# Reordering of the per-pass preparation schedule in the Mamba layer loop

A Trainium2 kernel in raw Bass, reviewed for correctness before it was run.

## The reference

~~~python
import numpy as np
import jax
import jax.numpy as jnp
def _softmax(x, axis=-1):
    return jax.nn.softmax(x, axis=axis)
def _gelu(x):
    return jax.nn.gelu(x, approximate=True)
def _silu(x):
    return jax.nn.silu(x)
def _sigmoid(x):
    return jax.nn.sigmoid(x)
def _layernorm(x, axis=-1, eps=1e-05):
    m = jnp.mean(x, axis=axis, keepdims=True)
    v = jnp.var(x, axis=axis, keepdims=True)
    return (x - m) / jnp.sqrt(v + eps)
def _scatter_add(tgt, idx, src, axis=0):
    return tgt.at[idx].add(src)
def _segment_sum(src, seg, n):
    return jax.ops.segment_sum(src, seg, n)
kernel_name = 'mk_recurrent_d2_jaxref_r8_7bc5c5'
def setup_inputs(seed: int=0):
    np.random.seed(seed)
    _w = jnp.asarray
    def _L0_attn_setup():
        import jax, jax.numpy as jnp
        import numpy as np
        import math
        DIM = 128
        NUM_HEADS = 16
        HEAD_DIM = DIM // NUM_HEADS
        MAX_BIAS = 8.0
        SCALE = HEAD_DIM ** (-0.5)
        def _alibi_slopes(n):
            def pow2(n):
                start = 2.0 ** (-2.0 ** (-(math.log2(n) - 3)))
                return [start * start ** i for i in range(n)]
            if math.log2(n).is_integer():
                return pow2(n)
            c = 2 ** math.floor(math.log2(n))
            return pow2(c) + _alibi_slopes(2 * c)[0::2][:n - c]
        def _rotate_half(t):
            t1, t2 = jnp.split(t, 2, axis=-1)
            return jnp.concatenate([-t2, t1], axis=-1)
        key = jax.random.key(seed)
        k1, k2, k3, k4 = jax.random.split(key, 4)
        B, N, C = (2, 256, DIM)
        x = jax.random.normal(k1, (B, N, C), dtype=jnp.float32)
        qkv_w = jax.random.normal(k2, (3 * C, C), dtype=jnp.float32) * C ** (-0.5)
        proj_w = jax.random.normal(k3, (C, C), dtype=jnp.float32) * C ** (-0.5)
        proj_b = jax.random.normal(k4, (C,), dtype=jnp.float32) * 0.01
        slopes = jnp.asarray(np.array(_alibi_slopes(NUM_HEADS), dtype=np.float32))
        return {'x': x, 'qkv_w': qkv_w, 'proj_w': proj_w, 'proj_b': proj_b, 'slopes': slopes}
    _L0_attn_in = _L0_attn_setup()
    def _L0_ffn_setup():
        import jax, jax.numpy as jnp
        import numpy as np
        DIM = 128
        HIDDEN = 384
        SCALE = 1.0 / 127.0
        def _dequant(w_int, dtype):
            return w_int.astype(dtype) * jnp.asarray(SCALE, dtype)
        key = jax.random.key(seed)
        k_x, k_g, k_u, k_d = jax.random.split(key, 4)
        x = jax.random.normal(k_x, (4, 256, DIM), dtype=jnp.float32)
        w_gate = jax.random.randint(k_g, (HIDDEN, DIM), -127, 128, dtype=jnp.int32)
        w_up = jax.random.randint(k_u, (HIDDEN, DIM), -127, 128, dtype=jnp.int32)
        w_down = jax.random.randint(k_d, (DIM, HIDDEN), -127, 128, dtype=jnp.int32)
        return {'x': x, 'w_gate': w_gate, 'w_up': w_up, 'w_down': w_down}
    _L0_ffn_in = _L0_ffn_setup()
    def _L1_attn_setup():
        import jax, jax.numpy as jnp
        import numpy as np
        DIM = 128
        DEPTH = 4
        D_STATE = 16
        D_CONV = 4
        D_INNER = 2 * DIM
        DT_RANK = (DIM + 15) // 16
        B_SZ, L = (4, 256)
        def _selective_scan(u, delta, A, Bm, Cm, D):
            def step(h, inp):
                u_t, d_t, b_t, c_t = inp
                dA = jnp.exp(d_t[:, :, None] * A)
                h = dA * h + (d_t * u_t)[:, :, None] * b_t[:, None, :]
                y = jnp.einsum('bds,bs->bd', h, c_t)
                return (h, y)
            h0 = jnp.zeros((u.shape[0], u.shape[2], A.shape[1]), u.dtype)
            xs = (u.transpose(1, 0, 2), delta.transpose(1, 0, 2), Bm.transpose(1, 0, 2), Cm.transpose(1, 0, 2))
            _, ys = jax.lax.scan(step, h0, xs)
            return ys.transpose(1, 0, 2) + u * D
        def _mamba_layer(x, in_w, cw, cb, xp_w, dtw, dtb, A_log, D, ow):
            xz = jnp.einsum('bld,ed->ble', x, in_w)
            xi, z = jnp.split(xz, 2, axis=-1)
            xc = jax.lax.conv_general_dilated(xi.transpose(0, 2, 1), cw[:, None, :], window_strides=(1,), padding=[(D_CONV - 1, 0)], feature_group_count=D_INNER, dimension_numbers=('NCH', 'OIH', 'NCH'))
            xc = jax.nn.silu(xc.transpose(0, 2, 1) + cb)
            dbc = jnp.einsum('bld,ed->ble', xc, xp_w)
            dt, Bm, Cm = jnp.split(dbc, [DT_RANK, DT_RANK + D_STATE], axis=-1)
            delta = jax.nn.softplus(jnp.einsum('blr,dr->bld', dt, dtw) + dtb)
            A = -jnp.exp(A_log)
            y = _selective_scan(xc, delta, A, Bm, Cm, D)
            y = y * jax.nn.silu(z)
            return jnp.einsum('bld,od->blo', y, ow)
        key = jax.random.key(seed)
        ks = jax.random.split(key, 10)
        s = 0.02
        x = jax.random.normal(ks[0], (B_SZ, L, DIM), jnp.float32)
        in_proj_w = jax.random.normal(ks[1], (DEPTH, 2 * D_INNER, DIM), jnp.float32) * s
        conv_w = jax.random.normal(ks[2], (DEPTH, D_INNER, D_CONV), jnp.float32) * 0.2
        conv_b = jnp.zeros((DEPTH, D_INNER), jnp.float32)
        x_proj_w = jax.random.normal(ks[3], (DEPTH, DT_RANK + 2 * D_STATE, D_INNER), jnp.float32) * s
        dt_proj_w = jax.random.normal(ks[4], (DEPTH, D_INNER, DT_RANK), jnp.float32) * s
        dt_proj_b = jnp.full((DEPTH, D_INNER), float(np.log(np.expm1(0.01))), jnp.float32)
        A_log = jnp.broadcast_to(jnp.log(jnp.arange(1, D_STATE + 1, dtype=jnp.float32)), (D_INNER, D_STATE))
        A_log = jnp.broadcast_to(A_log, (DEPTH, D_INNER, D_STATE))
        D = jnp.ones((DEPTH, D_INNER), jnp.float32)
        out_proj_w = jax.random.normal(ks[5], (DEPTH, DIM, D_INNER), jnp.float32) * s
        return {'x': x, 'in_proj_w': in_proj_w, 'conv_w': conv_w, 'conv_b': conv_b, 'x_proj_w': x_proj_w, 'dt_proj_w': dt_proj_w, 'dt_proj_b': dt_proj_b, 'A_log': A_log, 'D': D, 'out_proj_w': out_proj_w}
    _L1_attn_in = _L1_attn_setup()
    def _L1_ffn_setup():
        import jax, jax.numpy as jnp
        import numpy as np
        D_MODEL = 128
        D_FF = 512
        NUM_M = 2
        E_ROUTER = 8 * NUM_M - 1
        D_FF_R = D_FF // NUM_M
        TOP_K = NUM_M * 2 - 1
        B, T = (2, 256)
        def _expert_stack(x, W1, b1, W2, b2):
            h = jax.nn.gelu(jnp.einsum('btd,edf->ebtf', x, W1) + b1[:, None, None, :], approximate=False)
            return jnp.einsum('ebtf,efd->ebtd', h, W2) + b2[:, None, None, :]
        key = jax.random.key(seed)
        ks = jax.random.split(key, 12)
        s = lambda fan_in: 1.0 / np.sqrt(fan_in)
        x = jax.random.normal(ks[0], (B, T, D_MODEL), dtype=jnp.float32)
        sW1 = jax.random.uniform(ks[1], (1, D_MODEL, D_FF), jnp.float32, -s(D_MODEL), s(D_MODEL))
        sb1 = jax.random.uniform(ks[2], (1, D_FF), jnp.float32, -s(D_MODEL), s(D_MODEL))
        sW2 = jax.random.uniform(ks[3], (1, D_FF, D_MODEL), jnp.float32, -s(D_FF), s(D_FF))
        sb2 = jax.random.uniform(ks[4], (1, D_MODEL), jnp.float32, -s(D_FF), s(D_FF))
        rW1 = jax.random.uniform(ks[5], (E_ROUTER, D_MODEL, D_FF_R), jnp.float32, -s(D_MODEL), s(D_MODEL))
        rb1 = jax.random.uniform(ks[6], (E_ROUTER, D_FF_R), jnp.float32, -s(D_MODEL), s(D_MODEL))
        rW2 = jax.random.uniform(ks[7], (E_ROUTER, D_FF_R, D_MODEL), jnp.float32, -s(D_FF_R), s(D_FF_R))
        rb2 = jax.random.uniform(ks[8], (E_ROUTER, D_MODEL), jnp.float32, -s(D_FF_R), s(D_FF_R))
        gW = jax.random.uniform(ks[9], (D_MODEL, E_ROUTER), jnp.float32, -s(D_MODEL), s(D_MODEL))
        gb = jax.random.uniform(ks[10], (E_ROUTER,), jnp.float32, -s(D_MODEL), s(D_MODEL))
        return {'x': x, 'sW1': sW1, 'sb1': sb1, 'sW2': sW2, 'sb2': sb2, 'rW1': rW1, 'rb1': rb1, 'rW2': rW2, 'rb2': rb2, 'gW': gW, 'gb': gb}
    _L1_ffn_in = _L1_ffn_setup()
    _d = {'L0_attn_x': _L0_attn_in['x'], 'L0_attn_qkv_w': _L0_attn_in['qkv_w'], 'L0_attn_proj_w': _L0_attn_in['proj_w'], 'L0_attn_proj_b': _L0_attn_in['proj_b'], 'L0_attn_slopes': _L0_attn_in['slopes'], 'L0_ffn_w_gate': _L0_ffn_in['w_gate'], 'L0_ffn_w_up': _L0_ffn_in['w_up'], 'L0_ffn_w_down': _L0_ffn_in['w_down'], 'L1_attn_in_proj_w': _L1_attn_in['in_proj_w'], 'L1_attn_conv_w': _L1_attn_in['conv_w'], 'L1_attn_conv_b': _L1_attn_in['conv_b'], 'L1_attn_x_proj_w': _L1_attn_in['x_proj_w'], 'L1_attn_dt_proj_w': _L1_attn_in['dt_proj_w'], 'L1_attn_dt_proj_b': _L1_attn_in['dt_proj_b'], 'L1_attn_A_log': _L1_attn_in['A_log'], 'L1_attn_D': _L1_attn_in['D'], 'L1_attn_out_proj_w': _L1_attn_in['out_proj_w'], 'L1_ffn_sW1': _L1_ffn_in['sW1'], 'L1_ffn_sb1': _L1_ffn_in['sb1'], 'L1_ffn_sW2': _L1_ffn_in['sW2'], 'L1_ffn_sb2': _L1_ffn_in['sb2'], 'L1_ffn_rW1': _L1_ffn_in['rW1'], 'L1_ffn_rb1': _L1_ffn_in['rb1'], 'L1_ffn_rW2': _L1_ffn_in['rW2'], 'L1_ffn_rb2': _L1_ffn_in['rb2'], 'L1_ffn_gW': _L1_ffn_in['gW'], 'L1_ffn_gb': _L1_ffn_in['gb']}
    _x0 = _d['L0_attn_x']
    _d['L0_attn_x'] = jax.random.normal(jax.random.fold_in(jax.random.key(seed), 1), (2, 1024, 128), dtype=_x0.dtype)
    del _x0
    return _d
def reference(L0_attn_x, L0_attn_qkv_w, L0_attn_proj_w, L0_attn_proj_b, L0_attn_slopes, L0_ffn_w_gate, L0_ffn_w_up, L0_ffn_w_down, L1_attn_in_proj_w, L1_attn_conv_w, L1_attn_conv_b, L1_attn_x_proj_w, L1_attn_dt_proj_w, L1_attn_dt_proj_b, L1_attn_A_log, L1_attn_D, L1_attn_out_proj_w, L1_ffn_sW1, L1_ffn_sb1, L1_ffn_sW2, L1_ffn_sb2, L1_ffn_rW1, L1_ffn_rb1, L1_ffn_rW2, L1_ffn_rb2, L1_ffn_gW, L1_ffn_gb):
    def _L0_attn_ref(x, qkv_w, proj_w, proj_b, slopes):
        import jax, jax.numpy as jnp
        import numpy as np
        import math
        DIM = 128
        NUM_HEADS = 16
        HEAD_DIM = DIM // NUM_HEADS
        MAX_BIAS = 8.0
        SCALE = HEAD_DIM ** (-0.5)
        def _alibi_slopes(n):
            def pow2(n):
                start = 2.0 ** (-2.0 ** (-(math.log2(n) - 3)))
                return [start * start ** i for i in range(n)]
            if math.log2(n).is_integer():
                return pow2(n)
            c = 2 ** math.floor(math.log2(n))
            return pow2(c) + _alibi_slopes(2 * c)[0::2][:n - c]
        def _rotate_half(t):
            t1, t2 = jnp.split(t, 2, axis=-1)
            return jnp.concatenate([-t2, t1], axis=-1)
        B, N, C = x.shape
        H, D = (NUM_HEADS, HEAD_DIM)
        qkv = (x @ qkv_w.T).reshape(B, N, 3, H, D).transpose(2, 0, 3, 1, 4)
        q, k, v = (qkv[0], qkv[1], qkv[2])
        inv_freq = 1.0 / 10000.0 ** (jnp.arange(0, D, 2, dtype=jnp.float32) / D)
        freqs = jnp.arange(N, dtype=jnp.float32)[:, None] * inv_freq[None, :]
        sin = jnp.tile(jnp.sin(freqs), (1, 2))
        cos = jnp.tile(jnp.cos(freqs), (1, 2))
        q = q * cos + _rotate_half(q) * sin
        k = k * cos + _rotate_half(k) * sin
        attn = jnp.einsum('bhqd,bhkd->bhqk', q, k) * SCALE
        pos = jnp.arange(N, dtype=jnp.float32)
        diff = pos[None, :] - pos[:, None]
        diff = jnp.where(diff > 0, 0.0, diff)
        alibi = diff[None, :, :] * slopes[:, None, None] * MAX_BIAS
        attn = attn + alibi[None]
        w = jax.nn.softmax(attn, axis=-1)
        out = jnp.einsum('bhqk,bhkd->bhqd', w, v)
        out = out.transpose(0, 2, 1, 3).reshape(B, N, C)
        return out @ proj_w.T + proj_b
    def _L0_ffn_ref(x, w_gate, w_up, w_down):
        import jax, jax.numpy as jnp
        import numpy as np
        DIM = 128
        HIDDEN = 384
        SCALE = 1.0 / 127.0
        def _dequant(w_int, dtype):
            return w_int.astype(dtype) * jnp.asarray(SCALE, dtype)
        wg = _dequant(w_gate, x.dtype)
        wu = _dequant(w_up, x.dtype)
        wd = _dequant(w_down, x.dtype)
        gate = jnp.einsum('bsd,hd->bsh', x, wg)
        up = jnp.einsum('bsd,hd->bsh', x, wu)
        h = jax.nn.silu(gate) * up
        return jnp.einsum('bsh,dh->bsd', h, wd)
    def _L1_attn_ref(x, in_proj_w, conv_w, conv_b, x_proj_w, dt_proj_w, dt_proj_b, A_log, D, out_proj_w):
        import jax, jax.numpy as jnp
        import numpy as np
        DIM = 128
        DEPTH = 4
        D_STATE = 16
        D_CONV = 4
        D_INNER = 2 * DIM
        DT_RANK = (DIM + 15) // 16
        B_SZ, L = (4, 256)
        def _selective_scan(u, delta, A, Bm, Cm, D):
            def step(h, inp):
                u_t, d_t, b_t, c_t = inp
                dA = jnp.exp(d_t[:, :, None] * A)
                h = dA * h + (d_t * u_t)[:, :, None] * b_t[:, None, :]
                y = jnp.einsum('bds,bs->bd', h, c_t)
                return (h, y)
            h0 = jnp.zeros((u.shape[0], u.shape[2], A.shape[1]), u.dtype)
            xs = (u.transpose(1, 0, 2), delta.transpose(1, 0, 2), Bm.transpose(1, 0, 2), Cm.transpose(1, 0, 2))
            _, ys = jax.lax.scan(step, h0, xs)
            return ys.transpose(1, 0, 2) + u * D
        def _mamba_layer(x, in_w, cw, cb, xp_w, dtw, dtb, A_log, D, ow):
            xz = jnp.einsum('bld,ed->ble', x, in_w)
            xi, z = jnp.split(xz, 2, axis=-1)
            xc = jax.lax.conv_general_dilated(xi.transpose(0, 2, 1), cw[:, None, :], window_strides=(1,), padding=[(D_CONV - 1, 0)], feature_group_count=D_INNER, dimension_numbers=('NCH', 'OIH', 'NCH'))
            xc = jax.nn.silu(xc.transpose(0, 2, 1) + cb)
            dbc = jnp.einsum('bld,ed->ble', xc, xp_w)
            dt, Bm, Cm = jnp.split(dbc, [DT_RANK, DT_RANK + D_STATE], axis=-1)
            delta = jax.nn.softplus(jnp.einsum('blr,dr->bld', dt, dtw) + dtb)
            A = -jnp.exp(A_log)
            y = _selective_scan(xc, delta, A, Bm, Cm, D)
            y = y * jax.nn.silu(z)
            return jnp.einsum('bld,od->blo', y, ow)
        for i in range(DEPTH):
            x = _mamba_layer(x, in_proj_w[i], conv_w[i], conv_b[i], x_proj_w[i], dt_proj_w[i], dt_proj_b[i], A_log[i], D[i], out_proj_w[i])
        return x
    def _L1_ffn_ref(x, sW1, sb1, sW2, sb2, rW1, rb1, rW2, rb2, gW, gb):
        import jax, jax.numpy as jnp
        import numpy as np
        D_MODEL = 128
        D_FF = 512
        NUM_M = 2
        E_ROUTER = 8 * NUM_M - 1
        D_FF_R = D_FF // NUM_M
        TOP_K = NUM_M * 2 - 1
        B, T = (2, 256)
        def _expert_stack(x, W1, b1, W2, b2):
            h = jax.nn.gelu(jnp.einsum('btd,edf->ebtf', x, W1) + b1[:, None, None, :], approximate=False)
            return jnp.einsum('ebtf,efd->ebtd', h, W2) + b2[:, None, None, :]
        shared_enc = _expert_stack(x, sW1, sb1, sW2, sb2).sum(0)
        weights = jax.nn.softmax(x @ gW + gb, axis=-1)
        topv, topi = jax.lax.top_k(weights, TOP_K)
        gated = (jax.nn.one_hot(topi, E_ROUTER, dtype=weights.dtype) * topv[..., None]).sum(axis=-2)
        router_out = _expert_stack(x, rW1, rb1, rW2, rb2)
        router_enc = jnp.einsum('ebtd,bte->btd', router_out, gated)
        return shared_enc + router_enc + x
    x = L0_attn_x
    xn = _layernorm(x, axis=-1)
    s = _L0_attn_ref(xn, L0_attn_qkv_w, L0_attn_proj_w, L0_attn_proj_b, L0_attn_slopes)
    g = _silu(_L0_ffn_ref(xn, L0_ffn_w_gate, L0_ffn_w_up, L0_ffn_w_down))
    x = x + s * g
    xn = _layernorm(x, axis=-1)
    s = _L1_attn_ref(xn, L1_attn_in_proj_w, L1_attn_conv_w, L1_attn_conv_b, L1_attn_x_proj_w, L1_attn_dt_proj_w, L1_attn_dt_proj_b, L1_attn_A_log, L1_attn_D, L1_attn_out_proj_w)
    g = _silu(_L1_ffn_ref(xn, L1_ffn_sW1, L1_ffn_sb1, L1_ffn_sW2, L1_ffn_sb2, L1_ffn_rW1, L1_ffn_rb1, L1_ffn_rW2, L1_ffn_rb2, L1_ffn_gW, L1_ffn_gb))
    x = x + s * g
    return x
_drawn_inputs = setup_inputs
def setup_inputs(seed=0):
    import zlib
    import numpy as np
    out = dict(_drawn_inputs(seed))
    spreads = {'L1_attn_conv_b': (0.0, 0.1),
     'L1_attn_dt_proj_b': (-4.600165843963623, 0.2),
     'L1_attn_D': (1.0, 0.2)}
    factors = {}
    for name, (base, spread) in spreads.items():
        noise = np.random.default_rng([zlib.crc32(name.encode()), seed]).standard_normal(out[name].shape)
        drawn = base * np.exp(spread * noise) if base else spread * noise
        out[name] = jnp.asarray(drawn.astype(out[name].dtype))
    for name, factor in factors.items():
        out[name] = (out[name] * factor).astype(out[name].dtype)
    return out
~~~

## The kernel before

This version passed the check below.

Parts that the change does not touch are left out, as marked.

~~~python
from contextlib import ExitStack
import concourse.bass as bass
from concourse import mybir
F32 = mybir.dt.float32
BF16 = mybir.dt.bfloat16
I32 = mybir.dt.int32
ALU = mybir.AluOpType
ACT = mybir.ActivationFunctionType
AX = mybir.AxisListType
P = 128
BATCH, SEQ, DIM = 2, 1024, 128
TOK = BATCH * SEQ
TILES = TOK // P
HALF = 512
HEADS, HEAD_DIM = 16, 8
HEADS_PER_GROUP = 4
HEAD_GROUPS = HEADS // HEADS_PER_GROUP
GROUPS = BATCH * HEAD_GROUPS
QT = SEQ // P
PAIR_ROWS = 9 * HEAD_DIM
BIAS_R = 2 * (QT - 1)
BIAS_ROWS = 3 * BIAS_R
MAX_ROW = PAIR_ROWS + BIAS_ROWS
PACK_ROWS = MAX_ROW + 3
RING = 4
MAX_BIAS = 8.0
LN_EPS = 1e-5
HIDDEN = 384
QSCALE = 1.0 / 127.0
EXPERTS = 15
TOP_K = 3
STORES = 3 * BATCH * (2 + 2)
class Core:
    def __init__(self, nc, stack):
        self.nc, self.stack = nc, stack
    def sb(self, name, shape, dt=F32):
        return self.stack.enter_context(self.nc.sbuf_tensor(name, shape, dt))
    def ps(self, name, shape, dt=F32):
        return self.stack.enter_context(self.nc.psum_tensor(name, shape, dt))
    def sem(self, name):
        return self.stack.enter_context(self.nc.semaphore(name))
# ... lines 42 to 107 left out
def project_qkv(nc, whole, d, xnT, ident, v_all, tri_all, s8, w_ffn, parts_scr, bias_scr, stored, consts):
# ... lines 109 to 115 left out
    with ExitStack() as st:
# ... lines 117 to 127 left out
        N = TOK // HALF
# ... lines 129 to 212 left out
def attention(nc, whole, d, ident, v_all, tri_all, s8, parts_scr, bias_scr, o_all, xnT, w_ffn, mix_gate, stored, ahead):
# ... lines 214 to 218 left out
    with ExitStack() as st:
# ... lines 220 to 236 left out
        KH = HIDDEN // P
        N = TOK // HALF
# ... lines 239 to 242 left out
        LOADS = 9 + 9 + 3
        WEIGH_AT = (5, 7)
        LEAD = 30
# ... lines 246 to 451 left out
def project_and_mix(nc, whole, d, ident, o_all, x, mix_gate, w_proj, bias, loaded):
    names = ("turned", "recip", "o_read", "o_turned", "oT_copied", "proj_ready", "proj_read", "mul_done", "x_done")
    s = {n: whole.sem("d_" + n) for n in names}
    N = TOK // HALF
# ... lines 456 to 528 left out
ALL_EXPERTS = EXPERTS + 2
EXP_HID = 256
# ... lines 531 to 546 left out
def experts(nc, whole, d, ident, xn, xnT, gate_out, consts, ahead):
# ... lines 548 to 554 left out
    E, A = EXPERTS, ALL_EXPERTS
# ... lines 556 to 569 left out
        pg = c.ps("e_pg", [P, 2, HALF])
        block = st.enter_context(nc.Block())
        wide = lambda v: v.unsqueeze(2).to_broadcast([P, TILES, E])
        def load_w1(sp, e, par):
            sp.dma_start(w1[:, par, :], d["experts_w1"][bass.ds(e, 1)].rearrange("o c f -> (o c) f")).then_inc(w1_loaded[par], 16)
        def load_w2(sp, e, par):
            sp.dma_start(w2[:, par, :, :], d["experts_w2"][bass.ds(e, 1)].rearrange("o f k c -> (o f) k c")).then_inc(w2_loaded[par], 16)
        @block.sync
        def _(sp):
            load_ahead(sp, ahead)
            with sp.Fori(0, (A - 3) // 2) as i:
                for par in range(2):
                    sp.wait_ge(s["h_ready"], i * 8 + 4 * (par + 1))
                    load_w1(sp, i * 2 + (par + 2), par)
                    sp.wait_ge(s["y_ready"], i * 8 + 4 * (par + 1))
                    load_w2(sp, i * 2 + (par + 2), par)
            sp.wait_ge(s["h_ready"], 4 * (A - 2))
            load_w1(sp, A - 1, 0)
            sp.wait_ge(s["y_ready"], 4 * (A - 2))
            load_w2(sp, A - 1, 0)
        def hidden(pe, e, par, uses):
            pe.wait_ge(w1_loaded[par], uses * 16)
            for u in range(4):
                m, half = u // 2, u % 2
                pe.wait_ge(s["h_done"], e * 4 + (u + 1))
                for j in range(2):
                    at = half * SEQ + j * HALF
                    mm = pe.matmul(ph[:, u % 2, j * HALF:(j + 1) * HALF], w1[:, par, m * P:(m + 1) * P], xnT[:, at:at + HALF],
                                   start=True, stop=True)
                mm.then_inc(s["h_ready"], 1)
        def output(pe, e, par, uses):
            pe.wait_ge(w2_loaded[par], uses * 16)
            pe.wait_ge(s["h_done"], e * 4 + 6)
            for r in range(4):
                pe.wait_ge(s["y_read"], e * 16 + (4 * r + 12))
                for t in range(4 * r, 4 * r + 4):
                    for k in range(2):
                        mm = pe.matmul(py[:, r % 2, t % 4 * P:(t % 4 + 1) * P], hT[:, par, k, t * P:(t + 1) * P],
                                       w2[:, par, k, :], start=(k == 0), stop=(k == 1))
                mm.then_inc(s["y_ready"], 1)
        @block.tensor
        def _(pe):
            pe.wait_ge(s["gate_loaded"], 48)
            for t in range(TILES):
                mm = pe.matmul(pg[:, 0, t * 16:t * 16 + E], xnT[:, t * P:(t + 1) * P], w_gate[:, :], start=True, stop=True)
            mm.then_inc(s["logit_ready"], 1)
            hidden(pe, 0, 0, 1)
            pe.wait_ge(s["gated"], 1)
            for n in range(TILES // 4):
                if n >= 1:
                    pe.wait_ge(s["g_copied"], n)
                for t in range(4 * n, 4 * n + 4):
                    mm = pe.transpose(pg[0:A, 1, t % 4 * P:(t % 4 + 1) * P], gates_tok[:, t, :], ident[:, :])
                mm.then_inc(s["g_turned"], 1)
            pe.wait_ge(s["g_copied"], TILES // 4)
            pe.wait_ge(s["b_loaded"], 32)
            for n in range(TILES // 4):
                if n >= 1:
                    pe.wait_ge(s["acc_ready"], n)
                for t in range(4 * n, 4 * n + 4):
                    mm = pe.matmul(pg[:, 0, t % 4 * P:(t % 4 + 1) * P], gT[:, t * P:(t + 1) * P], b2[:, :], start=True, stop=True)
                mm.then_inc(s["b2_ready"], 1)
            with pe.Fori(0, (A - 1) // 2) as i:
                hidden(pe, i * 2 + 1, 1, i + 1)
                output(pe, i * 2, 0, i + 1)
                hidden(pe, i * 2 + 2, 0, i + 2)
                output(pe, i * 2 + 1, 1, i + 1)
            output(pe, A - 1, 0, (A + 1) // 2)
        @block.scalar
        def _(act):
            act.sem_inc(s["h_done"], 2)
            act.wait_ge(s["shift"], 1)
            act.activation(wt[:, :, :], wt[:, :, :], ACT.Exp).then_inc(s["expo"], 1)
            act.wait_ge(s["b_loaded"], 32)
            def transposed():
                for n in range(TILES // 4):
                    act.wait_ge(s["g_turned"], n + 1)
                    act.activation(gT[:, n * HALF:(n + 1) * HALF], pg[0:A, 1, :], ACT.Copy).then_inc(s["g_copied"], 1)
            def first(e, par):
                for u in range(4):
                    m, half = u // 2, u % 2
                    act.wait_ge(s["h_ready"], e * 4 + u + 1)
                    act.activation(hT[:, par, m, half * SEQ:(half + 1) * SEQ], ph[:, u % 2, :], ACT.Gelu,
                                   bias=b1[:, e, m:m + 1]).then_inc(s["h_done"], 1)
            first(0, 0)
            transposed()
            first(1, 1)
            with act.Fori(1, (A - 1) // 2) as i:
                for par in range(2):
                    for u in range(4):
                        m, half = u // 2, u % 2
                        if u == 0:
                            act.wait_ge(s["y_ready"], i * 8 + 4 * (par - 1))
                        act.wait_ge(s["h_ready"], i * 8 + (4 * par + u + 1))
                        act.sem_inc(s["begun"], 1)
                        bias = b1[:, bass.ds(i * 2 + par, 1), m:m + 1].rearrange("p o m -> p (o m)")
                        act.activation(hT[:, par, m, half * SEQ:(half + 1) * SEQ], ph[:, u % 2, :], ACT.Gelu,
                                       bias=bias).then_inc(s["h_done"], 1)
            act.wait_ge(s["y_ready"], 4 * (A - 2))
            first(A - 1, 0)
            for n in range(4):
                act.wait_ge(s["y_read"], TILES * A + 4 * n + 4)
                act.activation(gate_out[:, 4 * n:4 * n + 4, :], gate_out[:, 4 * n:4 * n + 4, :], ACT.Silu).then_inc(s["silu_done"], 1)
        @block.vector
        def _(dve):
            inc = lambda ins, name: (ins.then_inc(s[name], 1), dve.wait_ge(s[name], 1))
            dve.wait_ge(s["gate_loaded"], 48)
            dve.wait_ge(s["logit_ready"], 1)
            mx, total, inv, ngt, room = (small[:, n, :] for n in range(5))
            inc(dve.tensor_tensor(wt[:, :, :], pg[:, 0, 0:16 * TILES].rearrange("p (t e) -> p t e", e=16)[:, :, 0:E],
                                  b_gate[:, :].unsqueeze(1).to_broadcast([P, TILES, E]), ALU.add), "logit")
            inc(dve.tensor_reduce(mx, wt[:, :, :], AX.X, ALU.max), "top")
            dve.tensor_tensor(wt[:, :, :], wt[:, :, :], wide(mx), ALU.subtract).then_inc(s["shift"], 1)
            dve.wait_ge(s["expo"], 1)
            inc(dve.tensor_reduce(total, wt[:, :, :], AX.X, ALU.add), "total")
            inc(dve.reciprocal(inv, total), "inv")
            inc(dve.tensor_tensor(wt[:, :, :], wt[:, :, :], wide(inv), ALU.mult), "weight")
            for t in range(TILES):
                dve.max(best[:, t, :], wt[:, t, :]).then_inc(s["best"], 1)
            dve.wait_ge(s["best"], TILES)
            third = wide(best[:, :, TOP_K - 1])
            inc(dve.tensor_tensor(gt[:, :, :], wt[:, :, :], third, ALU.is_gt), "gt")
            inc(dve.tensor_tensor(eq[:, :, :], wt[:, :, :], third, ALU.is_equal), "eq")
            inc(dve.tensor_reduce(ngt, gt[:, :, :], AX.X, ALU.add), "ngt")
            inc(dve.tensor_scalar(room, ngt, -1.0, float(TOP_K), ALU.mult, ALU.add), "room")
            inc(dve.tensor_tensor_scan(cum[:, :, :].rearrange("p t e -> p (t e)"), restart[:, :, :].rearrange("p t e -> p (t e)"),
                                       eq[:, :, :].rearrange("p t e -> p (t e)"), 0.0, ALU.mult, ALU.add), "cum")
            inc(dve.tensor_tensor(cum[:, :, :], cum[:, :, :], wide(room), ALU.is_le), "allow")
            inc(dve.tensor_tensor(eq[:, :, :], eq[:, :, :], cum[:, :, :], ALU.mult), "both")
            inc(dve.tensor_tensor(gt[:, :, :], gt[:, :, :], eq[:, :, :], ALU.add), "pick")
            dve.memset(gates_tok[:, :, E:A], 1.0).then_inc(s["ones"], 1)
            dve.memset(gates[:, E:A, :], 1.0).then_inc(s["ones"], 1)
            dve.tensor_tensor(gates[:, 0:E, :].rearrange("p e t -> p t e"), wt[:, :, :], gt[:, :, :], ALU.mult).then_inc(s["ones"], 1)
            dve.wait_ge(s["ones"], 3)
            dve.tensor_tensor(gates_tok[:, :, 0:E], wt[:, :, :], gt[:, :, :], ALU.mult).then_inc(s["gated"], 1)
            for n in range(TILES // 4):
                dve.wait_ge(s["b2_ready"], n + 1)
                dve.tensor_tensor(gate_out[:, 4 * n:4 * n + 4, :], pg[:, 0, :].rearrange("p (t c) -> p t c", t=4),
                                  xn[:, 4 * n:4 * n + 4, :], ALU.add).then_inc(s["acc_ready"], 1)
            dve.wait_ge(s["acc_ready"], TILES // 4)
            dve.sem_inc(s["y_read"], TILES)
            with dve.Fori(0, A) as e:
                for t in range(TILES):
                    if t % 4 == 0:
                        dve.wait_ge(s["y_ready"], e * 4 + (t // 4 + 1))
                        dve.wait_ge(s["y_read"], e * 16 + (t + 4))
                    dve.scalar_tensor_tensor(out=gate_out[:, t, :], in0=py[:, t // 4 % 2, t % 4 * P:(t % 4 + 1) * P],
                                             scalar=gates[:, bass.ds(e, 1), t:t + 1].rearrange("p o t -> p (o t)"),
                                             in1=gate_out[:, t, :], op0=ALU.mult, op1=ALU.add).then_inc(s["y_read"], 1)
LAYERS, INNER, STATE, RANK, TAPS = 4, 256, 16, 8, 4
NH = INNER // P
COLS = TAPS + 1 + 1 + STATE + 1
X_ROWS = 3 * 2 * STATE + RANK
def mamba_weights(whole, c, d):
    t = {"w_loaded": whole.sem("m_w_loaded"), "wo_loaded": whole.sem("m_wo_loaded"), "sel_loaded": whole.sem("m_sel_loaded"),
         "sel": c.sb("m_sel", [6 * STATE, 2 * STATE, P], BF16),
         "w": c.sb("m_w", [P, 2 * INNER + NH * X_ROWS + NH * COLS]),
         "w_dt": c.sb("m_w_dt", [X_ROWS, INNER]), "w_out": c.sb("m_w_out", [P, NH, DIM])}
    loads = [(t["w"][:, :], d["mamba_w"][0], t["w_loaded"]),
             (t["w_dt"][X_ROWS - RANK:X_ROWS, :], d["mamba_w_dt"][0], t["w_loaded"]),
             (t["sel"][:, :, :], d["select"], t["sel_loaded"]), (t["w_out"][:, :, :], d["mamba_w_out"][0], t["wo_loaded"])]
    return t, loads
def mamba(nc, whole, d, ident, u, decay_xn, weights_of):
    names = ("pad_zero", "pre_ready", "pre_read", "tap0", "taps", "xc_done", "zs_done", "bc0",
             "bc1", "bc_ready", "dl_exp", "dl_ln", "delta", "du_done", "a_exp", "a_neg", "xd_done", "y_init",
             "b_ready", "b_copied", "c_ready", "exp_done", "drive_done", "scan_done", "prod_done", "y_done",
             "yg_done", "out_ready", "u_done", "begun", "act_begun", "sp_begun", "dve_begun")
    s = {n: whole.sem("m_" + n) for n in names}
    with ExitStack() as st:
        c = Core(nc, st)
        s["w_loaded"], s["wo_loaded"], s["sel_loaded"], sel, w, w_dt, w_out = (
            weights_of[n] for n in ("w_loaded", "wo_loaded", "sel_loaded", "sel", "w", "w_dt", "w_out"))
        w_in = w[:, 0:2 * INNER]
        w_x = w[:, 2 * INNER:2 * INNER + NH * X_ROWS].rearrange("p (k r) -> p k r", k=NH)
        cols = w[:, 2 * INNER + NH * X_ROWS:].rearrange("p (k r) -> p k r", k=NH)
        pad = c.sb("m_pad", [P, NH, TAPS - 1 + SEQ])
        zs = c.sb("m_zs", [P, NH, BATCH, SEQ])
        cv = c.sb("m_cv", [P, NH, BATCH, SEQ])
        xc = c.sb("m_xc", [P, NH, BATCH, SEQ])
        delta = c.sb("m_delta", [P, NH, BATCH, SEQ])
        du = c.sb("m_du", [P, NH, BATCH, SEQ])
        bcp = c.sb("m_bcp", [6 * STATE, BATCH, SEQ], BF16)
        bcq = c.sb("m_bcq", [6 * STATE, SEQ], BF16)
        bcr = c.sb("m_bcr", [6 * STATE, SEQ])
        dts = c.sb("m_dts", [X_ROWS, SEQ])
        a_pos = c.sb("m_a_pos", [P, NH, STATE])
        neg_a = c.sb("m_neg_a", [P, 2, NH * STATE])
        b_sb = c.sb("m_b_sb", [P, 4, SEQ])
        decay_more = c.sb("m_decay_more", [P, 2, SEQ])
        decay = (decay_xn[:, 0, :], decay_xn[:, 1, :], decay_more[:, 0, :], decay_more[:, 1, :])
        drive = c.sb("m_drive", [P, 2, SEQ])
        state = c.sb("m_state", [P, 2, SEQ])
        prod = c.sb("m_prod", [P, 2, SEQ])
        y = c.ps("m_y", [P, NH, SEQ])
        p_c = c.ps("m_p_c", [P, SEQ])
        p_b = c.ps("m_p_b", [P, HALF])
        aside = c.ps("m_aside", [P, HALF])
        block = st.enter_context(nc.Block())
        UNITS = 2 * STATE
        PRE = 14
        SCHEDULE = ((0, 5), (1, 6), (2, 7), (3, 8), (4, 9), (5, 10), (6, 11), (7, 12), (8, 14), (9, 17), (10, 20), (11, 21), (12, 22), (13, 23))
        place = {i: n for n, (i, _) in enumerate(SCHEDULE)}
        OUT_AT = (2, 3)
        LAG = 4
        B_LEAD = 4
        BIAS_COL, DT_COL, A_COL, D_COL = TAPS, TAPS + 1, TAPS + 2, COLS - 1
        cut = lambda n: slice(n * HALF, (n + 1) * HALF)
        def bank_of(i, alone):
            if not alone:
                return aside[:, :]
            if 4 <= i < 8:
                return aside[:, :]
            return (y[:, 0, cut(0)], y[:, 0, cut(1)], y[:, 1, cut(0)], y[:, 1, cut(1)], p_c[:, cut(0)], p_c[:, cut(1)])[i % 8]
        def passes(e, first, one):
            first()
            one(0, 0, (0, 1), None)
            with e.Fori(0, LAYERS - 1) as l:
                one(l, 1, (l + 1, 0), (l, 0))
                one(l + 1, 0, (l + 1, 1), (l, 1))
            one(LAYERS - 1, 1, None, (LAYERS - 1, 0))
        @block.sync
        def _(sp):
            def weights(l):
                sp.dma_start(w[:, :], d["mamba_w"][bass.ds(l, 1)].rearrange("o p f -> (o p) f")).then_inc(s["w_loaded"], 16)
                sp.dma_start(w_dt[X_ROWS - RANK:X_ROWS, :], d["mamba_w_dt"][bass.ds(l, 1)].rearrange("o r f -> (o r) f")).then_inc(s["w_loaded"], 16)
            def out_weights(l):
                sp.dma_start(w_out[:, :, :], d["mamba_w_out"][bass.ds(l, 1)].rearrange("o p k f -> (o p) k f")).then_inc(s["wo_loaded"], 16)
            with sp.Fori(0, LAYERS - 1) as l:
                sp.wait_ge(s["xd_done"], l * BATCH + 2)
                sp.sem_inc(s["sp_begun"], 1)
                weights(l + 1)
                sp.wait_ge(s["u_done"], (l * BATCH + 2) * 2 + 3)
                sp.sem_inc(s["sp_begun"], 1)
                out_weights(l + 1)
        @block.tensor
        def _(pe):
            def prepare(l, b, i, alone=False):
                K = l * BATCH + b
                bank = bank_of(i, alone)
                if i == 0:
                    pe.wait_ge(s["w_loaded"], l * 32 + 32)
                    pe.wait_ge(s["u_done"], K * 2 + 1)
                if not alone or i >= 4 and i not in (9, 11, 12, 13):
                    pe.wait_ge(s["pre_read"], K * PRE + (place[i] + 1))
                if i < 8:
                    m, n = i // 2, i % 2
                    mm = pe.matmul(bank[:, :], w_in[:, m * P:(m + 1) * P], u[:, b * SEQ + n * HALF:b * SEQ + (n + 1) * HALF],
                                   start=True, stop=True)
                elif i < 10:
                    n = i - 8
                    pe.wait_ge(s["xc_done"], K + 1)
                    for k in range(NH):
                        mm = pe.matmul(bank[0:X_ROWS, :], w_x[:, k, :], xc[:, k, b, cut(n)], start=(k == 0), stop=(k == NH - 1))
                else:
                    h, n = (i - 10) % 2, (i - 10) // 2
                    pe.wait_ge(s["bc0"], K * 2 + 2)
                    mm = pe.matmul(bank[:, :], w_dt[X_ROWS - RANK:X_ROWS, h * P:(h + 1) * P], dts[X_ROWS - RANK:X_ROWS, cut(n)],
                                   start=True, stop=True)
                mm.then_inc(s["pre_ready"], 1)
            def output(l, b, n, prepared):
                K = l * BATCH + b
                if n == 0:
                    pe.wait_ge(s["yg_done"], K * NH + 4)
                    pe.wait_ge(s["wo_loaded"], l * 16 + 16)
                    pe.wait_ge(s["pre_read"], prepared * PRE + 1)
                pe.wait_ge(s["u_done"], K * 2 + (n + 3))
                for k in range(NH):
                    mm = pe.matmul(aside[:, :], w_out[:, k, :], cv[:, k, b, cut(n)], start=(k == 0), stop=(k == NH - 1))
                mm.then_inc(s["out_ready"], 1)
            def b_row(K, si, b, n):
                if si == 0 and n == 0:
                    pe.wait_ge(s["bc_ready"], K * 2 + 2)
                pe.wait_ge(s["b_copied"], (K * STATE + si) * 2 + (n + 1))
                pe.matmul(p_b[:, :], sel[:, si, :], bcp[:, b, cut(n)], start=True, stop=True).then_inc(s["b_ready"], 1)
            def c_rows(K, si, b):
                pe.wait_ge(s["prod_done"], (K * STATE + si) * 2 + 2)
                for n in range(2):
                    mm = pe.matmul(p_c[:, cut(n)], sel[:, STATE + si, :], bcp[:, b, cut(n)], start=True, stop=True)
                mm.then_inc(s["c_ready"], 1)
            def start_y(K, b, h):
                pe.wait_ge(s["xd_done"], K + 1)
                pe.wait_ge(s["yg_done"], K * NH + (h + 1))
                for n in range(2):
                    pe.matmul(y[:, h, cut(n)], ident[:, :], cv[:, h, b, cut(n)], start=True, stop=True,
                              skip_group_check=True)
            def add_y(U, h):
                pe.wait_ge(s["prod_done"], U + 3)
                for n in range(2):
                    mm = pe.matmul(y[:, h, cut(n)], ident[:, :], prod[:, h, cut(n)], start=False, stop=True, skip_group_check=True)
                mm.then_inc(s["y_done"], 1)
            def first():
                for i, _ in SCHEDULE:
                    prepare(0, 0, i, True)
                for q in range(B_LEAD):
                    b_row(0, q // 2, 0, q % 2)
            def one(l, b, following, before):
                K = l * BATCH + b
                for p in range(UNITS):
                    si, h = p // 2, p % 2
                    if h == 0:
                        c_rows(K, si, b)
                    if before or p > 0:
                        add_y(K * UNITS + (p - 1), 1 - h)
                    if p < NH:
                        start_y(K, b, p)
                    q = p + B_LEAD
                    if q < UNITS:
                        b_row(K, q // 2, b, q % 2)
                    elif following:
                        b_row(K + 1, (q - UNITS) // 2, following[1], q % 2)
                    if before and p in OUT_AT:
                        output(before[0], before[1], OUT_AT.index(p), K + 1)
                    if following:
                        for i, at in SCHEDULE:
                            if p == at:
                                prepare(following[0], following[1], i)
            pe.sem_inc(s["y_done"], 2)
            pe.wait_ge(s["sel_loaded"], 16)
            passes(pe, first, one)
            K = LAYERS * BATCH - 1
            add_y(K * UNITS + UNITS - 1, 1)
            for n in range(2):
                output(LAYERS - 1, 1, n, K + 1)
        @block.scalar
        def _(act):
            def read(l, b, i, alone=False):
                K = l * BATCH + b
                bank = bank_of(i, alone)
                act.wait_ge(s["pre_ready"], K * PRE + (place[i] + 1))
                if i < 4:
                    m, n = i // 2, i % 2
                    at = TAPS - 1 + n * HALF
                    act.activation(pad[:, m, at:at + HALF], bank[:, :], ACT.Copy).then_inc(s["pre_read"], 1)
                    if n == 1:
                        act.wait_ge(s["pad_zero"], 1)
                        act.wait_ge(s["pre_read"], K * PRE + (place[i] + 2))
                        act.activation(cv[:, m, b, :], pad[:, m, 0:SEQ], ACT.Identity,
                                       scale=cols[:, m, 0:1], bias=cols[:, m, BIAS_COL:BIAS_COL + 1]).then_inc(s["tap0"], 1)
                elif i < 8:
                    m, n = (i - 4) // 2, i % 2
                    act.activation(zs[:, m, b, cut(n)], bank[:, :], ACT.Copy).then_inc(s["pre_read"], 1)
                elif i < 10:
                    n = i - 8
                    act.activation(dts[X_ROWS - RANK:X_ROWS, cut(n)], bank[X_ROWS - RANK:X_ROWS, :], ACT.Copy)
                    act.activation(bcp[:, b, cut(n)], bank[0:6 * STATE, :], ACT.Copy).then_inc(s["bc0"], 1)
                else:
                    h, n = (i - 10) % 2, (i - 10) // 2
                    bias = cols[:, h, DT_COL:DT_COL + 1]
                    act.activation(cv[:, h, b, cut(n)], bank[:, :], ACT.Identity, bias=bias)
                    act.activation(delta[:, h, b, cut(n)], bank[:, :], ACT.Abs, bias=bias).then_inc(s["pre_read"], 1)
            def gates(l, b, K):
                act.wait_ge(s["pre_read"], K * PRE + (place[7] + 2))
                act.activation(zs[:, :, b, :], zs[:, :, b, :], ACT.Silu).then_inc(s["zs_done"], 1)
            def rest(l, b, p):
                K = l * BATCH + b
                if p == 17:
                    act.wait_ge(s["taps"], K * 6 + 6)
                    act.activation(xc[:, :, b, :], cv[:, :, b, :], ACT.Silu).then_inc(s["xc_done"], 1)
                if p == 23:
                    act.wait_ge(s["pre_read"], K * PRE + (place[9] + 2))
                    act.activation(bcq[:, :], bcr[:, :], ACT.Copy).then_inc(s["bc1"], 1)
                if p == 25 and b == 0:
                    act.activation(a_pos[:, :, :], cols[:, :, A_COL:A_COL + STATE], ACT.Exp).then_inc(s["a_exp"], 1)
                if p == 28:
                    act.wait_ge(s["pre_read"], K * PRE + (place[13] + 2))
                    act.activation(delta[:, :, b, :], delta[:, :, b, :], ACT.Exp, scale=-1.0).then_inc(s["dl_exp"], 1)
                if p == 29:
                    act.wait_ge(s["dl_exp"], K + 1)
                    act.activation(delta[:, :, b, :], delta[:, :, b, :], ACT.Ln, bias=1.0).then_inc(s["dl_ln"], 1)
                if p == 30:
                    act.wait_ge(s["delta"], K + 1)
                    for h in range(NH):
                        x_d = act.activation(cv[:, h, b, :], xc[:, h, b, :], ACT.Copy, scale=cols[:, h, D_COL:D_COL + 1])
                    x_d.then_inc(s["xd_done"], 1)
            def copy_b(K, si, n):
                S = K * STATE + si
                act.wait_ge(s["b_ready"], S * 2 + (n + 1))
                act.wait_ge(s["drive_done"], S * 2 + 1)
                act.sem_inc(s["act_begun"], 1)
                act.activation(b_sb[:, si % 4, cut(n)], p_b[:, :], ACT.Copy).then_inc(s["b_copied"], 1)
            def first():
                for p in range(UNITS):
                    for i, at in SCHEDULE:
                        if p == at + LAG:
                            read(0, 0, i, True)
                    rest(0, 0, p)
            def one(l, b, following, before):
                K = l * BATCH + b
                for p in range(UNITS):
                    si, h = p // 2, p % 2
                    if p == 0:
                        act.wait_ge(s["delta"], K + 1)
                        act.wait_ge(s["a_neg"], l + 1)
                    act.wait_ge(s["scan_done"], K * UNITS + (p + 1))
                    act.sem_inc(s["act_begun"], 1)
                    act.activation(decay[p % 4], delta[:, h, b, :], ACT.Exp,
                                   scale=neg_a[:, bass.ds(l % 2, 1), h * STATE + si:h * STATE + si + 1].rearrange("p o a -> p (o a)")).then_inc(s["exp_done"], 1)
                    copy_b(K, si, h)
                    if before and p - LAG in OUT_AT:
                        pK, n = before[0] * BATCH + before[1], OUT_AT.index(p - LAG)
                        act.wait_ge(s["out_ready"], pK * 2 + (n + 1))
# ... lines 971 to 973 left out
                    if following:
                        for i, at in SCHEDULE:
                            if p == at + LAG:
                                read(following[0], following[1], i)
# ... lines 978 to 985 left out
            K = LAYERS * BATCH - 1
# ... lines 987 to 990 left out
        def _(pool):
# ... lines 992 to 994 left out
            def one(l, b, following, before):
                K = l * BATCH + b
# ... lines 997 to 1007 left out
        def _(dve):
            def prepare(l, b, p, alone=False):
                K = l * BATCH + b
# ... lines 1011 to 1037 left out
            def gate_y(l, b, h):
                K = l * BATCH + b
# ... lines 1040 to 1045 left out
            def one(l, b, following, before):
                K = l * BATCH + b
# ... lines 1048 to 1094 left out
def program(nc, d, out, debug=None):
    with ExitStack() as stack:
        whole = Core(nc, stack)
        dram = lambda name, shape, dt=F32: nc.dram_tensor(name, shape, dt, kind="Internal").ap()
# ... lines 1099 to 1150 left out
def layout(a):
# ... lines 1152 to 1162 left out
    cos = np.tile(np.cos(ang).T, (2 * HEADS, 1))
    sin = np.tile(np.concatenate([-np.sin(ang).T, np.sin(ang).T]), (HEADS, 1))
# ... lines 1165 to 1180 left out
    m["bias_keys"] = np.tile(np.stack(rows_k).astype(f32), (8, 1))
    m["bias_queries"] = np.ascontiguousarray(np.repeat(np.tile(np.stack(rows_q).astype(f32), (3, 1))[:, None, :], HEADS_PER_GROUP, axis=1)).astype(bf)
# ... lines 1183 to 1209 left out
    m["select"] = np.ascontiguousarray(np.tile(np.repeat(np.eye(2 * STATE)[:, :, None], P, axis=2), (3, 1, 1))).astype(bf)
    return m
_OUT = (BATCH, SEQ, DIM)
def kernel(**inputs):
# ... lines 1214 to 1218 left out
    d = {n[3:]: nc.dram_tensor(n, v.shape, mybir.dt.from_np(v.dtype), kind="ExternalInput").ap() for n, v in arrays.items()}
    out = nc.dram_tensor("out", _OUT, F32, kind="ExternalOutput").ap()
# ... lines 1221 to 1224 left out
~~~

## The change

Each pass of the Mamba loop hides the next pass's projections behind the 32 scan steps, following `SCHEDULE`. The change issues the four gate (z) projections last, at steps 24 to 27. The convolution input, the B/C/dt projection and the delta projection now come first in the sequence. The gate is needed only after the scan, so nothing in the delta chain has to queue behind it. All counts follow through `place`.

~~~diff
--- before.py
+++ after.py
@@ -766,9 +766,9 @@
         aside = c.ps("m_aside", [P, HALF])
         block = st.enter_context(nc.Block())
         UNITS = 2 * STATE
         PRE = 14
-        SCHEDULE = ((0, 5), (1, 6), (2, 7), (3, 8), (4, 9), (5, 10), (6, 11), (7, 12), (8, 14), (9, 17), (10, 20), (11, 21), (12, 22), (13, 23))
+        SCHEDULE = ((0, 5), (1, 6), (2, 7), (3, 8), (8, 14), (9, 17), (10, 20), (11, 21), (12, 22), (13, 23), (4, 24), (5, 25), (6, 26), (7, 27))
         place = {i: n for n, (i, _) in enumerate(SCHEDULE)}
         OUT_AT = (2, 3)
         LAG = 4
         B_LEAD = 4
~~~

## The check

The check is the build for the chip, then a run in the instruction-level simulator with its race detector on. The run must end, and the outputs must be finite and agree with the reference within bounds. The ways it can end:

A. it passes
B. a data race: two accesses to the same memory (SBUF, PSUM or DRAM) that nothing orders, a PSUM bank conflict among them
C. a semaphore race: a wait that different increments can meet, or an increment or clear that is not ordered with a wait and can change what the wait sees
D. deadlock or hang: instructions wait on each other for ever, whether the build finds the cycle, the simulator stops, or the run times out
E. NaN or inf turns up in an output or on the way
F. wrong values: finite, but they differ from the reference by more than the check allows
G. a read of memory that was never written or still holds another tile's data, or an access out of bounds
H. the build refuses the kernel: no space, an operand or instruction that the hardware rules do not allow, or a check of the builder such as low-precision accumulation
I. the chip stops the program with an error

## The review, before the run

**New order.** `place` becomes 0–3 → 0–3, 8 → 4, 9 → 5, 10–13 → 6–9 and 4–7 → 10–13. With `LAG = 4`, ScalarE reads units 4, 5, 6 and 7 at p = 28, 29, 30 and 31. The last read still falls inside the 32 steps.

**Bank `aside`, steady state: safe.** Every `prepare` waits `K * PRE + (place[i] + 1)` on `pre_read`. The existing waits imply a starting count of 1, so the previous unit has been read. Unit 4 waits for 11 and unit 7 for 14. The next pass's `output` waits `prepared * PRE + 1`, which covers unit 7's read.

**Banks in the prologue: safe.** Unit 8 waits for 5, so the reads of 0–3 have released all four `y` halves for 8–11. Units 12 and 13 take `p_c` for the first time. Units 4–7 use `aside`, each with its own wait. `c_rows` comes after `b_row`, whose `b_copied` counts need ScalarE to have left `first`.

**Progress: safe in the visible code.** The read at ScalarE step p needs PE step p − 4. `copy_b` at that step already needs the `b_row` issued there just before `prepare`. Unit 7 at PE step 27 waits for the read at ScalarE p = 30, and `b_row` 31 already waits for the copy at p = 30. No cycle is added.

**`pre_read` consumers: safe where visible.** The delta `Exp` at p = 28 waits for 11, which covers unit 13. `gates` now waits for 15. `first` never calls it, so it must run for a pass whose reads are complete, not at the following pass's p = 17.

**`zs` and `u`: safe.** `zs` is written later than before, so its reuse distance grows. `u` for that batch is rewritten only after a later `output`.

**Weights `w`: least trusted.** `w_in` is a slice of the single buffer `w`. SP refills all of it with `weights(l + 1)` after only `sp.wait_ge(s["xd_done"], l * BATCH + 2)`. That count is reached when ScalarE finishes the `x_d` activations for batch 1 of layer l, in `rest` at p = 30.

In the old order all fourteen projections had been read by p = 27, so `xd_done` implied that `w` was free. Now p = 30 reads unit 6, then runs `x_d` and increments `xd_done`. Unit 7 is read only at p = 31.

Unit 7's matmul reads `w_in[:, 3 * P:4 * P]`. It is released by unit 6's read, and its completion reaches ScalarE only through `pre_ready` at p = 31. ScalarE has no edge from that matmul before `xd_done`. The DMA into `w` and the matmul's read of `w` are therefore unordered for l = 0, 1 and 2. For l = 0 the threshold is 2, reached in pass (0, 0) while it prepares (0, 1).

One indirect path could close this. `x_d` waits for `delta` from VectorE. If VectorE computed `delta` after product 28, it would have waited for `c_rows` at PE step 28, which follows unit 7 in PE program order. The VectorE lines are not shown. The surrounding timing argues against it: ScalarE runs about four steps ahead, so `dl_ln` at p = 29 lines up with VectorE steps 25 to 27, and `delta` belongs there.

In simulated time the matmul is short. Two 1024-column activations and a DMA start separate it from the overwrite, so values may well stay right. A race detector would still object.

**Numerics and shapes** are unchanged; the same matmuls run with the same operands.

Chances: A 16%, B 71%, C 3%, D 4%, E 1%, F 3%, G 1%, H 1%, I 0%.

Forecast: B.

## The result

The version failed with a data race.

~~~text
RaceCondition: Single-core race (core 0)
WRITE(m_w) without proper synchronization with prior op READ(m_w) which is PE instruction #2910, but this WRITE is only synchronized with PE instructions through #2906. The current op is SDMA packets on HWDGE queue of SP (qSPDynamicHW) engines 0,1,2,3,4,5,6,7,8,9,10,11,12,13,14,15 (#280 on engine 0).
Prior Instruction I-4289 :  PE Matmult wait:S[m_pre_read]>=28 out=[dt.float32@m_aside_set:[[512, 128], [1, 512]]] in=[dt.float32@xnT_set+1536:[[2048, 128], [1, 512]], dt.float32@m_w_set+384:[[766, 128], [1, 128]]] start_tensor_calc=True stop_tensor_calc=True tile_size=(128, 128) tile_position=(0, 0)  update:S[m_pre_ready]++1
Current Instruction I-4003 :  SP DMACopy out=[dt.float32@m_w_set:[[766, 128], [1, 766]], R64[SP_bcreg0_lo:SP_bcreg0_hi]] in=[dt.float32@in_mamba_w_set:R[SP_tmp_4001][[766, 128], [1, 766]], R64[SP_bcreg0_lo:SP_bcreg0_hi]] queue=qSPDynamicHW mode=Copy oob_is_err=True cce_op=AluOpType.bypass single_packet=False ant_dge_precooked=True  update:S[m_w_loaded]+=16
~~~

## The repair

A later version passed the same check. Against the failing version:

~~~diff
--- before.py
+++ after.py
@@ -790,18 +790,19 @@
         @block.sync
         def _(sp):
             def weights(l):
                 sp.dma_start(w[:, :], d["mamba_w"][bass.ds(l, 1)].rearrange("o p f -> (o p) f")).then_inc(s["w_loaded"], 16)
                 sp.dma_start(w_dt[X_ROWS - RANK:X_ROWS, :], d["mamba_w_dt"][bass.ds(l, 1)].rearrange("o r f -> (o r) f")).then_inc(s["w_loaded"], 16)
             def out_weights(l):
                 sp.dma_start(w_out[:, :, :], d["mamba_w_out"][bass.ds(l, 1)].rearrange("o p k f -> (o p) k f")).then_inc(s["wo_loaded"], 16)
             with sp.Fori(0, LAYERS - 1) as l:
                 sp.wait_ge(s["xd_done"], l * BATCH + 2)
+                sp.wait_ge(s["pre_read"], (l * BATCH + 2) * PRE + 1)
                 sp.sem_inc(s["sp_begun"], 1)
                 weights(l + 1)
                 sp.wait_ge(s["u_done"], (l * BATCH + 2) * 2 + 3)
                 sp.sem_inc(s["sp_begun"], 1)
                 out_weights(l + 1)
         @block.tensor
         def _(pe):
             def prepare(l, b, i, alone=False):
                 K = l * BATCH + b
~~~

## Why

**Which accesses collided.** The read in the message can be identified from its operands. `m_w_set+384` is column `3 * P` of `w`, so m = 3. `xnT_set+1536` is `b * SEQ + n * HALF` with b = 1 and n = 1. That is i = 7, the last gate projection. Its wait, `m_pre_read>=28`, is `K * PRE + (place[7] + 1)` = 14 + 14, so K = 1: layer 0, batch 1, prepared during pass (0, 0).

The write covers 766 columns. That is all of `w`: 512 for `w_in`, 208 for `w_x` and 46 for `cols`. It is the first DMA of `weights(l + 1)`.

**What should have ordered them.** On the trip l = 0 SP refills `w` after one wait only, `sp.wait_ge(s["xd_done"], l * BATCH + 2)`. ScalarE raises `xd_done` in `rest` at p = 30, so the count says nothing about work ScalarE consumes later.

In the old `SCHEDULE` the last unit was `(13, 23)`, read at p = 27. The `Exp` at p = 28 waited for `place[13] + 2` = 15 above `K * PRE`, that is, for all fourteen reads. `xd_done` therefore implied that every projection had finished with `w`.

In the new `SCHEDULE`, `place[13]` is 9, so the same `Exp` waits only for 11. Units 6 and 7 are read at p = 30 and p = 31. Unit 7's matmul may start only after unit 6's read at p = 30, and ScalarE learns of its completion through `pre_ready` at p = 31. By then `xd_done` may already have released the DMA.

**The numbers in the message.** The write is ordered only through PE #2906, and the read is #2910. Counting one instruction per `matmul` call, PE issues four after unit 6: two in `add_y` at p = 27, one in `b_row`, then unit 7. So #2906 is unit 6's matmul. The order known to SP ends at unit 6, as the read at p = 30 followed by `x_d` would give. It also shows that no path through VectorE's `delta` reached as far as unit 7.

**The repair.** The one added line is `sp.wait_ge(s["pre_read"], (l * BATCH + 2) * PRE + 1)`. For l = 0 it waits for 29: the starting count of 1 that the other waits imply, plus 28 reads, the last being ScalarE's read of unit 7 for K = 1. ScalarE makes that read only after `pre_ready` reports the matmul complete, so the refill follows every projection.

The wait for `xd_done` was kept: `x_d` itself reads `cols`, which is also part of `w`, and its last activation raises that count. ScalarE issues unit 7's read after `x_d`, so the new wait may cover `x_d` too; the repair without the old wait was not run. For l = 1 and 2 the thresholds are 57 and 85, with the same meaning.

This is a cure, not a way to quiet the checker: the added edge rests on the completion of the reader. The new `SCHEDULE` stays as it was, and the later version passes. Moving unit 7's read ahead of p = 30 might also restore the implied order; not run.

**Not settled.** The run stopped at this race, so it does not show whether outputs would have been right. The checker names the read as the prior operation, so in this run the matmul came first. The trips l = 1 and 2 have the same missing order by the code, but the message shows only K = 1.

## On a chip

It could do harm: if PE fell behind, the DMA could replace the layer's gate weights before or while unit 7's matmul read them, giving wrong gate values with no error. This rests on the code and on the Trainium skill's "Trainium Architecture — The Big Picture", which says that engines synchronise only through semaphores and that unsynchronised access to the same memory is a real hazard. How often it would happen is not shown; the two `x_d` activations and the DMA's own latency leave the matmul a head start if PE has by then passed the `add_y` and `b_row` waits of p = 27.

## The review in hindsight

The review named the fault and chose the right letter. The deciding step was to ask what the wait for `xd_done` stood for, rather than only whether the renumbered `pre_read` waits still matched: "In the old order all fourteen projections had been read by p = 27, so `xd_done` implied that `w` was free." It then set the increment at p = 30 against unit 7's read at p = 31, and named the slice `w_in[:, 3 * P:4 * P]` that the message reports as `m_w_set+384`.

It left one possible path open, through VectorE's `delta`, and judged it unlikely from timing. The message closes it: the write is ordered only through #2906, which by count is unit 6's matmul. Its remark that values might stay right was not tested, since the run ended at the race.

## What to carry to other kernels

When work is reordered, list every buffer that the moved work reads and find the wait that lets the buffer be refilled. If that wait is on another step's semaphore, it protects the buffer only while that step is ordered after the completion of the last read. Waits computed from the schedule's positions move with it, but a refill that waits on a fixed later step does not. Check that the refill waits for a count that cannot be reached before the last reader has completed, and check for each other reader of the buffer which wait covers it before an old wait is dropped.
